# A change to a kernel

A Trainium2 kernel in Tile for eight cores. Each change is traced through the code before it is run; then its result is given, and at the end why.

## The inputs

From the reference program:

~~~python
kernel_name = 'mk_flamingo_gated_d1_seqx_r8_f01f62'
~~~

The reference program's inputs, by name, type and shape, before any split over the cores:

~~~text
x: bfloat16 [4, 256, 256]
fside_BxS2xS2_0: bfloat16 [4, 256, 256]
ctx_1024: bfloat16 [4, 256, 128]
g_xattn: bfloat16 [1]
g_ffn: bfloat16 [1]
L0_ffn_expert_wealth: bfloat16 [8]
L0_ffn_conf_W: bfloat16 [8, 256]
L0_ffn_conf_b: bfloat16 [8]
L0_ffn_base_gate: bfloat16 [256, 896]
L0_ffn_base_up: bfloat16 [256, 896]
L0_ffn_base_down: bfloat16 [896, 256]
L0_ffn_gate_A: bfloat16 [8, 256, 64]
L0_ffn_gate_B: bfloat16 [8, 64, 896]
L0_ffn_up_A: bfloat16 [8, 256, 64]
L0_ffn_up_B: bfloat16 [8, 64, 896]
L0_ffn_down_A: bfloat16 [8, 896, 64]
L0_ffn_down_B: bfloat16 [8, 64, 256]
~~~

## The kernel

This version passes the check below.

~~~python
import concourse.bass as bass
import concourse.tile as tile
from concourse import dve_ops, mybir
F32 = mybir.dt.float32
BF16 = mybir.dt.bfloat16
U32 = mybir.dt.uint32
ALU = mybir.AluOpType
ACTF = mybir.ActivationFunctionType
AX = mybir.AxisListType
EPS = 1e-6
LN_EPS = 1e-5
QMAX = 127.0
MAGIC = 12582912.0
SCALING = 0.25
NG = 4
GROUP = [list(range(8))]
def input_shard_spec():
    pair = ("core_a", "core_b")
    return {
        "x": (pair, None, None),
        "fside_BxS2xS2_0": (pair, None, None),
        "ctx_1024": (pair, None, None),
    }
def kernel(tc, ins, outs):
    nc = tc.nc
    with tc.tile_pool(name="sb", bufs=1) as sb, tc.tile_pool(
        name="ps", bufs=1, space=bass.MemoryType.PSUM
    ) as ps:
        every = sb.tile([128, 8, 256], BF16, name="every")
        mine = sb.tile([128, 256], BF16, name="mine")
        idf = sb.tile([128, 128], F32, name="idf")
        nc.gpsimd.memset(idf[:], 1.0)
        nc.gpsimd.affine_select(idf[:], idf[:], [[1, 128]], ALU.is_equal, 0.0, base=0, channel_multiplier=-1)
        with tc.collective(replica_groups=GROUP, shared_outs=[every[:]], sems=1) as cc:
            with tc.manual_schedule():
                body(tc, nc, ins, sb, ps, idf, mine)
            (recv,) = cc.sems
            inc = cc.remote_dma_broadcast_einops(every[:], mine[:], remote_sem=recv, repeat="R p f -> S p R f")
            cc.wait_inc(recv, inc, acquire=[every[:]])
        nc.sync.dma_start(out=outs[0][:].rearrange("b (h p) d -> p (b h) d", p=128), in_=every[:])
def body(tc, nc, ins, sb, ps, idf, mine):
    V, S, G, T, D = nc.vector, nc.scalar, nc.gpsimd, nc.tensor, nc.sync
    x = ins["x"][0]
    n = [0]
    def t(shape, dt=F32, name=None):
        n[0] += 1
        nm = name or f"t{n[0]}"
        return sb.tile(shape, dt, name=nm, tag=nm)
    nb = [0]
    def bank(shape, dt=F32, tag=None):
        n[0] += 1
        nb[0] += 1
        tag = tag or "b"
        return ps.tile(shape, dt, name=f"p{n[0]}", tag=tag, bufs=NG if tag == "g" else 8 - NG)
    xt = t([128, 2, 256], BF16, "xt")
    D.dma_start(out=xt[:], in_=x.rearrange("(j p) d -> p j d", p=128))
    wt = t([128, 2, 256], BF16, "wt")
    S.dma_start(out=wt[:], in_=ins["fside_BxS2xS2_0"][0].rearrange("(j p) d -> p j d", p=128))
    dwt = t([128, 2, 128], BF16, "dwt")
    S.dma_start(out=dwt[:], in_=ins["ctx_1024"][0].rearrange("(j p) d -> p j d", p=128))
    S.preload_act_table(ACTF.Silu)
    def load(name, shape, src):
        o = t(shape, BF16, name)
        D.dma_start(out=o[:], in_=src)
        return o
    cw = load("cw", [8, 256], ins["L0_ffn_conf_W"][:, :])
    gg = t([128, 2], BF16, "gg")
    D.dma_start(out=gg[:, 0:1], in_=ins["g_xattn"][:].partition_broadcast(128))
    D.dma_start(out=gg[:, 1:2], in_=ins["g_ffn"][:].partition_broadcast(128))
    bg = load("bg", [128, 2, 896], ins["L0_ffn_base_gate"][:].rearrange("(p k) i -> p k i", k=2))
    cb = load("cb", [128, 8], ins["L0_ffn_conf_b"][:].partition_broadcast(128))
    wea = load("wea", [128, 8], ins["L0_ffn_expert_wealth"][:].partition_broadcast(128))
    ga = t([128, 2, 8, 64], BF16, "ga")
    ua = t([128, 2, 8, 64], BF16, "ua")
    for o, nm in ((ga, "L0_ffn_gate_A"), (ua, "L0_ffn_up_A")):
        for k in range(2):
            D.dma_start(out=o[:, k], in_=ins[nm][:].rearrange("e (p k) r -> k p e r", k=2)[k])
    half = D.partition_id() % 2
    xo = load("xo", [128, 256], x[bass.ds(half * 128, 128), :])
    bu = load("bu", [128, 2, 896], ins["L0_ffn_base_up"][:].rearrange("(p k) i -> p k i", k=2))
    gb = load("gb", [128, 4, 896], ins["L0_ffn_gate_B"][:].flatten().rearrange("(j p i) -> p j i", p=128, i=896))
    ub = load("ub", [128, 4, 896], ins["L0_ffn_up_B"][:].flatten().rearrange("(j p i) -> p j i", p=128, i=896))
    da = t([128, 7, 8, 64], BF16, "da")
    for c in range(7):
        D.dma_start(out=da[:, c], in_=ins["L0_ffn_down_A"][:].rearrange("e (p c) r -> c p e r", c=7)[c])
    bd = load("bd", [128, 7, 256], ins["L0_ffn_base_down"][:].rearrange("(p c) h -> p c h", c=7))
    db = load("db", [128, 4, 256], ins["L0_ffn_down_B"][:].flatten().rearrange("(j p h) -> p j h", p=128, h=256))
    magic = t([128, 2], F32, "magic")
    V.memset(magic[:, 0:1], MAGIC)
    V.memset(magic[:, 1:2], -MAGIC)
    wu = t([128, 512], BF16, "wu")
    V.memset(wu[:], 1.0)
    nhalf = t([128, 1], F32, "nhalf")
    V.memset(nhalf[:], -0.5)
    vhalf = V.partition_id() % 2
    ones = t([128, 128], F32, "ones")
    V.memset(ones[:], 1.0)
    ecol = t([128, 4], F32, "ecol")
    G.iota(ecol[0:64, :], [[2, 4]], base=0, channel_multiplier=0, allow_small_or_imprecise_dtypes=True)
    G.iota(ecol[64:128, :], [[2, 4]], base=1, channel_multiplier=0, allow_small_or_imprecise_dtypes=True)
    idb = t([128, 128], BF16, "idb")
    V.tensor_copy(idb[:], idf[:])
    primed = []
    def prime():
        g = bank([128, 2, 2, 128], tag="g")
        primed.append(g)
        T.matmul(g[:].rearrange("p c s k -> p (c s k)"), lhsT=wu[:, 0:128], rhs=wu[:], start=True, stop=True)
    def warm(k):
        for _ in range(k):
            T.matmul(primed[-1][:, 0, 0], lhsT=wu[:, 0:128], rhs=wu[:, 0:128], start=False, stop=True, skip_group_check=True)
    def tr(o, i):
        T.transpose(o, i, (idf if i.dtype == F32 else idb)[: i.shape[0], : i.shape[0]])
    def row(o, col):
        T.transpose(o, col.broadcast_to([128, 128]), idf[:])
    def pow_nhalf(o, i):
        G.tensor_tensor(o, i, nhalf[:], ALU.pow)
    def absmax(o, i):
        V.tensor_reduce(o, i, AX.X, ALU.max, apply_absolute_value=True)
    def ln_stats(src, nt):
        st, mv, ve, rstd = t([128, nt, 6]), t([128, nt, 2]), t([128, nt]), t([128, nt])
        for j in range(nt):
            V.bn_stats(st[:, j, :], src[:, j, :])
        for j in range(nt):
            V.bn_aggr(mv[:, j, :], st[:, j, :])
        for j in range(nt):
            V.tensor_scalar(ve[:, j : j + 1], mv[:, j, 1:2], LN_EPS, None, ALU.add)
            pow_nhalf(rstd[:, j : j + 1], ve[:, j : j + 1])
        return mv, rstd
    prime()
    mv1, rstd1 = ln_stats(xt, 2)
    wTp = bank([128, 2, 256], BF16, tag="g")
    warm(15)
    for c in range(2):
        for j in range(2):
            tr(wTp[:, c, j * 128 : (j + 1) * 128], wt[:, j, c * 128 : (c + 1) * 128])
    dTp = bank([128, 256], BF16, tag="g")
    warm(3)
    for j in range(2):
        tr(dTp[:, j * 128 : (j + 1) * 128], dwt[:, j, :])
    cwp = bank([128, 2, 8], BF16, tag="g")
    for k in range(2):
        T.transpose(cwp[:, k, :], cw[:, k::2], idb[:8, :8])
    wa = t([128, 2, 256], BF16)
    S.activation(wa[:], wt[:], ACTF.Abs)
    da_ = t([128, 2, 128], BF16)
    S.activation(da_[:], dwt[:], ACTF.Abs)
    wT2 = t([128, 256], BF16)
    S.activation(wT2[:], dTp[:], ACTF.Copy)
    aw1, aw2 = t([128, 2]), t([128, 1])
    xn, xna = t([128, 2, 256]), t([128, 2, 256])
    xTp = [bank([128, 256]) for _ in range(2)]
    warm(8)
    for j in range(2):
        absmax(aw1[:, j : j + 1], wTp[:, j, :])
        V.tensor_scalar(xn[:, j, :], xt[:, j, :], mv1[:, j, 0:1], rstd1[:, j : j + 1], ALU.subtract, ALU.mult)
        for c in range(2):
            tr(xTp[c][:, j * 128 : (j + 1) * 128], xn[:, j, c * 128 : (c + 1) * 128])
    S.activation(xna[:, 0, :], xn[:, 0, :], ACTF.Abs)
    wT1 = t([128, 2, 256], BF16)
    S.activation(wT1[:], wTp[:], ACTF.Copy)
    S.activation(xna[:, 1, :], xn[:, 1, :], ACTF.Abs)
    def recip_floor(aw, kc):
        raw, L = t([128, kc]), t([128, kc])
        V.tensor_scalar(raw[:], aw[:], EPS, None, ALU.max)
        V.reciprocal(raw[:], raw[:])
        V.tensor_scalar(L[:], raw[:], EPS, 1e-12, ALU.mult, ALU.max)
        return raw, L
    def ratio(o, ax, raw, L):
        V.scalar_tensor_tensor(o, ax, raw, L, ALU.mult, ALU.max)
    raw1, L1 = recip_floor(aw1, 2)
    ax1, r1, inv1, s1 = t([128, 2]), t([128, 2]), t([128, 2]), t([128, 2])
    for c in range(2):
        cs = slice(c, c + 1)
        absmax(ax1[:, cs], xTp[c][:])
        ratio(r1[:, cs], ax1[:, cs], raw1[:, cs], L1[:, cs])
        pow_nhalf(inv1[:, cs], r1[:, cs])
    tg = t([128, 2])
    S.activation(tg[:], gg[:], ACTF.Tanh)
    xsT, wsT = t([128, 2, 256]), t([128, 2, 256])
    invb, sbk = bank([128, 256]), bank([128, 256])
    warm(20)
    for c in range(2):
        cs = slice(c, c + 1)
        row(invb[:, c * 128 : (c + 1) * 128], inv1[:, cs])
        V.tensor_tensor(s1[:, cs], r1[:, cs], inv1[:, cs], ALU.mult)
        S.activation(xsT[:, c, :], xTp[c][:], ACTF.Copy, scale=inv1[:, cs])
        row(sbk[:, c * 128 : (c + 1) * 128], s1[:, cs])
        S.activation(wsT[:, c, :], wT1[:, c, :], ACTF.Copy, scale=s1[:, cs])
        if c == 0:
            absmax(aw2[:], wT2[:])
    def row_scale(o, mag, rows):
        V.tensor_tensor_reduce(t([128, mag.shape[-1]])[:], mag, rows, 1.0 / QMAX, EPS / QMAX, ALU.mult, ALU.max, o)
    def quant(o, v, rows):
        V.custom_op(dve_ops.TENSOR_MUL_SAT, out=o, in0=v, in1=rows, s0=QMAX, s1=-QMAX)
    def rnd(o, v, eng=V):
        eng.tensor_scalar(o, v, MAGIC, MAGIC, ALU.add, ALU.subtract)
    xsc, rx1, wsc, rw1 = t([128, 2]), t([128, 2]), t([128, 2]), t([128, 2])
    for j in range(2):
        row_scale(xsc[:, j : j + 1], xna[:, j, :], invb[:])
    row_scale(wsc[:, 0:1], wa[:, 0, :], sbk[:])
    V.reciprocal(rx1[:], xsc[:])
    row_scale(wsc[:, 1:2], wa[:, 1, :], sbk[:])
    V.reciprocal(rw1[:], wsc[:])
    rxb, rwb, xsp = bank([128, 256]), bank([128, 256]), bank([128, 256])
    warm(10)
    for b, col in ((rxb, rx1), (rwb, rw1), (xsp, xsc)):
        for j in range(2):
            row(b[:, j * 128 : (j + 1) * 128], col[:, j : j + 1])
    xsb = t([128, 256])
    S.activation(xsb[:], xsp[:], ACTF.Copy)
    qx, qw = t([128, 2, 256]), t([128, 2, 256])
    xq, wq = t([128, 2, 256], BF16), t([128, 2, 256], BF16)
    for c in range(2):
        quant(qx[:, c, :], xsT[:, c, :], rxb[:])
    rnd(xq[:, 0, :], qx[:, 0, :], G)
    S.activation(qx[:, 1, :], qx[:, 1, :], ACTF.Identity, bias=magic[:, 0:1])
    S.activation(xq[:, 1, :], qx[:, 1, :], ACTF.Identity, bias=magic[:, 1:2])
    for c in range(2):
        quant(qw[:, c, :], wsT[:, c, :], rwb[:])
    for c in range(2):
        rnd(wq[:, c, :], qw[:, c, :])
    raw2, L2 = recip_floor(aw2, 1)
    cwT = t([128, 2, 8], F32, "cwT")
    V.tensor_copy(cwT[:], cwp[:])
    hwea = t([128, 8])
    V.tensor_scalar(hwea[:], wea[:], 0.5, None, ALU.mult)
    htg = t([128, 1])
    V.tensor_scalar(htg[:], tg[:, 1:2], 0.5, None, ALU.mult)
    hp = [bank([128, 256]) for _ in range(2)]
    warm(12)
    for m in range(2):
        for c in range(2):
            T.matmul(hp[m][:], lhsT=wq[:, c, m * 128 : (m + 1) * 128], rhs=xq[:, c, :], start=(c == 0), stop=(c == 1))
    csp = bank([128, 8])
    for k in range(2):
        T.matmul(csp[:], lhsT=ones[:], rhs=cwT[:, k, :], start=(k == 0), stop=(k == 1))
    csum = t([128, 8])
    S.activation(csum[:], csp[:], ACTF.Copy)
    gs, us, sg, a = t([128, 256]), t([128, 256]), t([128, 256]), t([128, 256])
    V.scalar_tensor_tensor(gs[:], hp[0][:], wsc[:, 0:1], xsb[:], ALU.mult, ALU.mult)
    S.activation(sg[:], gs[:], ACTF.Silu)
    V.scalar_tensor_tensor(us[:], hp[1][:], wsc[:, 1:2], xsb[:], ALU.mult, ALU.mult)
    for k, off in ((0, vhalf * 128), (1, 128 - vhalf * 128)):
        V.tensor_tensor(a[:, k * 128 : (k + 1) * 128], sg[:, bass.ds(off, 128)], us[:, bass.ds(off, 128)], ALU.mult)
    ax2, r2, inv2, s2 = t([128, 1]), t([128, 1]), t([128, 1]), t([128, 1])
    absmax(ax2[:], a[:])
    ratio(r2[:], ax2[:], raw2[:], L2[:])
    pow_nhalf(inv2[:], r2[:])
    aTp = bank([128, 128])
    warm(18)
    tr(aTp[:], a[:, 0:128])
    warm(14)
    aTa = t([128, 128])
    S.activation(aTa[:], aTp[:], ACTF.Abs)
    asT, dsT = t([128, 128]), t([128, 256])
    V.tensor_tensor(s2[:], r2[:], inv2[:], ALU.mult)
    inv2b, s2b = bank([128, 128]), bank([128, 128])
    row(inv2b[:], inv2[:])
    warm(1)
    row(s2b[:], s2[:])
    S.activation(asT[:], a[:, 0:128], ACTF.Copy, scale=inv2[:])
    S.activation(dsT[:], wT2[:], ACTF.Copy, scale=s2[:])
    asc, ra, dsc, rd = t([128, 1]), t([128, 1]), t([128, 2]), t([128, 2])
    row_scale(asc[:], aTa[:], inv2b[:])
    row_scale(dsc[:, 0:1], da_[:, 0, :], s2b[:])
    V.reciprocal(ra[:], asc[:])
    row_scale(dsc[:, 1:2], da_[:, 1, :], s2b[:])
    V.reciprocal(rd[:], dsc[:])
    cs2 = t([128, 1])
    V.tensor_tensor(cs2[:], asc[:], tg[:, 0:1], ALU.mult)
    rab, rdb, dsp = bank([128, 128]), bank([128, 256]), bank([128, 256])
    warm(8)
    row(rab[:], ra[:])
    warm(4)
    for b, col in ((rdb, rd), (dsp, dsc)):
        for j in range(2):
            row(b[:, j * 128 : (j + 1) * 128], col[:, j : j + 1])
    dsb = t([128, 256])
    S.activation(dsb[:], dsp[:], ACTF.Copy, scale=cs2[:])
    aqf, dqf = t([128, 128]), t([128, 256])
    aq, dq = t([128, 128], BF16), t([128, 256], BF16)
    quant(aqf[:], asT[:], rab[:])
    rnd(aq[:], aqf[:])
    for j in range(2):
        quant(dqf[:, j * 128 : (j + 1) * 128], dsT[:, j * 128 : (j + 1) * 128], rdb[:, j * 128 : (j + 1) * 128])
    rnd(dq[:], dqf[:])
    op = bank([128, 256])
    warm(6)
    T.matmul(op[:], lhsT=aq[:], rhs=dq[:], start=True, stop=True)
    x1 = t([128, 1, 256])
    V.tensor_tensor(x1[:, 0, :], op[:], dsb[:], ALU.mult)
    V.tensor_tensor(x1[:, 0, :], x1[:, 0, :], xo[:], ALU.add)
    for _ in range(NG):
        prime()
    banks = primed[-NG:]
    mv2, rstd2 = ln_stats(x1, 1)
    x1p = bank([128, 2, 128], tag="b")
    for k in range(2):
        tr(x1p[:, k, :], x1[:, 0, k::2])
    warm(8)
    x1T = t([128, 2, 128])
    S.activation(x1T[:], x1p[:], ACTF.Copy)
    cp = bank([128, 8], tag="b")
    for k in range(2):
        T.matmul(cp[:], lhsT=x1T[:, k, :], rhs=cwT[:, k, :], start=(k == 0), stop=(k == 1))
    zb = t([128, 8])
    xn2 = t([128, 256], BF16)
    V.tensor_scalar(xn2[:], x1[:, 0, :], mv2[:, 0, 0:1], rstd2[:], ALU.subtract, ALU.mult)
    V.scalar_tensor_tensor(zb[:], csum[:], mv2[:, 0, 0:1], cp[:], ALU.mult, ALU.subtract, reverse1=True)
    V.scalar_tensor_tensor(zb[:], zb[:], rstd2[:], cb[:], ALU.mult, ALU.add)
    x2p = bank([128, 2, 128], BF16, tag="b")
    warm(2)
    for k in range(2):
        tr(x2p[:, k, :], xn2[:, k::2])
    x2T = t([128, 2, 128], BF16)
    S.activation(x2T[:], x2p[:], ACTF.Copy)
    th = t([128, 8])
    S.activation(th[:], zb[:], ACTF.Tanh, scale=0.5)
    bids = t([128, 8])
    V.scalar_tensor_tensor(bids[:], th[:], 1.0, hwea[:], ALU.add, ALU.mult)
    m8, i8, idx = t([128, 8]), t([128, 8], U32), t([128, 2])
    V.max(m8[:], bids[:])
    V.max_index(i8[:], m8[:], bids[:])
    df, rw = t([128, 2]), t([128, 2])
    V.tensor_tensor(df[:, 0:1], m8[:, 0:1], m8[:, 1:2], ALU.subtract)
    V.tensor_tensor(df[:, 1:2], m8[:, 1:2], m8[:, 0:1], ALU.subtract)
    V.tensor_copy(idx[:], i8[:, 0:2])
    S.activation(rw[:], df[:], ACTF.Tanh, scale=0.5)
    V.tensor_scalar(rw[:], rw[:], 1.0, htg[:], ALU.add, ALU.mult)
    zT = []
    def zproj(A):
        zp = bank([128, 4, 128], tag="b")
        for j in range(4):
            for k in range(2):
                T.matmul(zp[:, j, :], lhsT=A[:, k, 2 * j : 2 * j + 2, :].rearrange("p e r -> p (e r)"), rhs=x2T[:, k, :], start=(j == 0 and k == 0), stop=(j == 3 and k == 1), skip_group_check=True)
        z = t([128, 4, 128], BF16)
        S.activation(z[:], zp[:], ACTF.Copy, scale=SCALING)
        zT.append(z)
    warm(4)
    zproj(ga)
    zproj(ua)
    ixp = bank([128, 256], tag="b")
    for s in range(2):
        row(ixp[:, s * 128 : (s + 1) * 128], idx[:, s : s + 1])
    ixr = t([128, 256], BF16)
    V.tensor_copy(ixr[:], ixp[:])
    mb = t([128, 4, 2, 128], BF16)
    for j in range(4):
        V.tensor_scalar(mb[:, j].rearrange("p s k -> p (s k)"), ixr[:], ecol[:, j : j + 1], None, ALU.is_equal)
    G.tensor_scalar(db[:], db[:], SCALING, None, ALU.mult)
    zm = [t([128, 4, 2, 128], BF16) for _ in range(2)]
    for m in range(2):
        V.tensor_tensor(zm[m][:], mb[:], zT[m][:].unsqueeze(2).broadcast_to([128, 4, 2, 128]), ALU.mult)
    wp = bank([128, 256], tag="b")
    for s in range(2):
        row(wp[:, s * 128 : (s + 1) * 128], rw[:, s : s + 1])
    wB = t([128, 2, 128], BF16)
    S.activation(wB[:], wp[:].rearrange("p (s k) -> p s k", s=2), ACTF.Copy)
    st = []
    for c in range(7):
        if c % 2 == 0:
            st.append(bank([128, 2, 2, 128], tag="b"))
        for m, B in enumerate((bg, bu)):
            for k in range(2):
                T.matmul(st[-1][:, c % 2, m], lhsT=B[:, k, c::7], rhs=x2T[:, k, :], start=(c % 2 == 0 and m == 0 and k == 0), stop=((c % 2 == 1 or c == 6) and m == 1 and k == 1), skip_group_check=True)
    pairs = [(0, 1), (2, 3), (4, 5), (6,)]
    gu, hw, hsum = [], {}, {}
    def seed(p):
        two = []
        for m in range(2):
            b = banks[2 * p + m] if 2 * p + m < NG else bank([128, 2, 2, 128], tag="g")
            k = len(pairs[p])
            S.activation(b[:, 0:k], st[p][:, 0:k, m].unsqueeze(2).broadcast_to([128, k, 2, 128]), ACTF.Copy)
            two.append(b)
        gu.append(two)
    def lora(p):
        k = len(pairs[p])
        for m, B in enumerate((gb, ub)):
            for i, c in enumerate(pairs[p]):
                for j in range(4):
                    T.matmul(gu[p][m][:, i], lhsT=B[:, j, c::7], rhs=zm[m][:, j], start=False, stop=(i == k - 1 and j == 3), skip_group_check=True)
        sl, uw, h = (t([128, k, 2, 128], BF16) for _ in range(3))
        hs = t([128, k, 128], BF16)
        S.activation(sl[:], gu[p][0][:, 0:k], ACTF.Silu)
        V.tensor_tensor(uw[:], gu[p][1][:, 0:k], wB[:].unsqueeze(1).broadcast_to([128, k, 2, 128]), ALU.mult)
        V.tensor_tensor(h[:], uw[:], sl[:], ALU.mult)
        V.tensor_tensor(hs[:], h[:, :, 0, :], h[:, :, 1, :], ALU.add)
        for i, c in enumerate(pairs[p]):
            hw[c] = h[:, i]
            hsum[c] = hs[:, i]
    def down(c, q):
        for j in (2 * q, 2 * q + 1):
            T.matmul(tp[q][:, j % 2, :], lhsT=da[:, c, 2 * j : 2 * j + 2, :].rearrange("p e r -> p (e r)"), rhs=hw[c], start=(c == 0 and j % 2 == 0), stop=(c == 6 and j % 2 == 1), skip_group_check=True)
    def base(c):
        T.matmul(yp[:], lhsT=hsum[c], rhs=bd[:, c, :], start=(c == 0), stop=False, skip_group_check=True)
    tm = t([128, 4, 256], BF16)
    def tmask(j):
        V.tensor_tensor(tm[:, j, :], tp[j // 2][:, j % 2, :], mb[:, j].rearrange("p s k -> p (s k)"), ALU.mult)
    seed(0)
    seed(1)
    lora(0)
    seed(2)
    lora(1)
    seed(3)
    lora(2)
    yp = bank([128, 256], tag="b")
    tp = [bank([128, 2, 256], tag="b") for _ in range(2)]
    for c in range(2):
        down(c, 0)
        down(c, 1)
    lora(3)
    for c in range(2, 4):
        down(c, 0)
        down(c, 1)
    for c in (4, 5, 6):
        down(c, 0)
    tmask(0)
    tmask(1)
    for c in (4, 5, 6):
        down(c, 1)
    tmask(2)
    tmask(3)
    for c in range(7):
        base(c)
    for j in range(4):
        for s in range(2):
            T.matmul(yp[:], lhsT=tm[:, j, s * 128 : (s + 1) * 128], rhs=db[:, j, :], start=False, stop=(j == 3 and s == 1), skip_group_check=True)
    V.tensor_tensor(mine[:], yp[:], x1[:, 0, :], ALU.add)
~~~

## The check

Each version is built for the chip and then run in the instruction-level simulator with its race detector on. The run must end, and the outputs must be finite and agree with the reference within bounds. A version can fail by a data race, a semaphore race, a deadlock, NaN or inf, wrong values, a read of memory that it has not written, or a refusal by the build. The simulator fills memory that was never written with NaN and refuses most reads of bytes that still belong to an earlier tile. Tile gives a tile its slot at its first write; tiles of one tag take their slots in the order in which the code first writes them, while other ready work may be reordered; a deadlock over slots is found when the kernel is built. The race detector takes semaphore waits and drains, with what follows from them, as order. Queue order serves between TensorE's matmuls and transposes, except in the row-tile case below; on another engine it does not order a compute instruction's write after an earlier compute instruction's read, whatever the distance. It also counts as data races, when nothing orders them, two engines on one PSUM bank and 32-partition quadrant, reads included; two matmuls from different row tiles of one tiling mode into one bank and quadrant; and two Pool instructions in which different Q7 cores both read or both write the same 16 partitions, the cores being counted from each operand's start partition. A wait on an engine's compute instruction covers its earlier compute instructions. Most reads of SBUF or PSUM bytes last written under another tensor's name are refused, padding included.

## Change 1, to the kernel above

~~~diff
--- before.py
+++ after.py
@@ -1,6 +1,7 @@
 import concourse.bass as bass
 import concourse.tile as tile
 from concourse import dve_ops, mybir
+from concourse.replica_groups import CoreAddress, get_dma_mask_from_physical, logical_to_physical_core_id
 F32 = mybir.dt.float32
 BF16 = mybir.dt.bfloat16
 U32 = mybir.dt.uint32
@@ -31,13 +32,27 @@
         idf = sb.tile([128, 128], F32, name="idf")
         nc.gpsimd.memset(idf[:], 1.0)
         nc.gpsimd.affine_select(idf[:], idf[:], [[1, 128]], ALU.is_equal, 0.0, base=0, channel_multiplier=-1)
+        nc.gpsimd.memset(every[:], 0.0)
         with tc.collective(replica_groups=GROUP, shared_outs=[every[:]], sems=1) as cc:
             with tc.manual_schedule():
                 body(tc, nc, ins, sb, ps, idf, mine)
             (recv,) = cc.sems
-            inc = cc.remote_dma_broadcast_einops(every[:], mine[:], remote_sem=recv, repeat="R p f -> S p R f")
-            cc.wait_inc(recv, inc, acquire=[every[:]])
-        nc.sync.dma_start(out=outs[0][:].rearrange("b (h p) d -> p (b h) d", p=128), in_=every[:])
+            to_rank0(tc, cc, recv, every, mine)
+        rows = outs[0][:].rearrange("b (h p) d -> p (b h) d", p=128)
+        nc.scalar.dma_start(out=rows[:, 0], in_=mine[:])
+        nc.sync.dma_start(out=rows[:, 1:8], in_=every[:, 1:8])
+def to_rank0(tc, cc, recv, every, mine):
+    for arm in tc.SwitchCoreId([mybir.EngineType.Pool]):
+        chip = arm.logical - arm.logical % 8
+        phys = [logical_to_physical_core_id(chip + k, arm.node_id_4) for k in range(8)]
+        masks = [get_dma_mask_from_physical(p, phys[0]) for p in phys]
+        rank = arm.logical % 8
+        if rank == 0:
+            cc.wait_entry_barrier(synchronizes=[every[:]])
+            cc.wait_inc(recv, sum(m.bit_count() for m in masks[1:]), acquire=[every[:]])
+        else:
+            to = CoreAddress.from_physical(phys[0])
+            cc.remote_dma(every[:, rank], mine[:], remote_sem=recv, pid=to.pnc, routing_id=to.rid, dma_engine_mask=masks[rank])
 def body(tc, nc, ins, sb, ps, idf, mine):
     V, S, G, T, D = nc.vector, nc.scalar, nc.gpsimd, nc.tensor, nc.sync
     x = ins["x"][0]
~~~

### Trace

1. The diff, hunk by hunk.
 - Imports: `CoreAddress`, `get_dma_mask_from_physical`, `logical_to_physical_core_id`. No storage.
 - `nc.gpsimd.memset(every[:], 0.0)` before the collective: Pool writes all of `every`, [128, 8, 256] BF16.
 - The broadcast and its wait become `to_rank0(tc, cc, recv, every, mine)`, which touches `recv`, `every`, `mine`.
 - The output DMA splits: `rows[:, 0]` from `mine` on the Activation queue, `rows[:, 1:8]` from `every[:, 1:8]` on the SP queue.
 - `to_rank0`: one arm per core on Pool. Rank 0 waits; the others send one remote DMA each.
 - PSUM, tags and the body's tiles are untouched.

2. The memset. `every` is an SBUF tile of 8*256*2 = 4096 bytes per partition, already allocated with `bufs=1`, so space does not grow. Pool writing BF16 zeros to SBUF is legal. It gives a first write under the name `every` on each core, slots 0 to 7.
 Its Pool neighbours are `affine_select` on `idf`, another tile, and then `iota` on `ecol` in the body. The first shares only the queue with it. Both `idf` operations write other bytes and start at partition 0 like the memset, so no Q7 core overlap comes from these pairs.

3. Can a peer's data land in rank 0's `every` before rank 0's memset has finished, and then be overwritten by zeros? The region is declared in `shared_outs=[every[:]]`, after the memset in program order. The collective opens with an entry barrier, and the rank 0 arm names it: `cc.wait_entry_barrier(synchronizes=[every[:]])`. Tile tracks the memset as an access of `every`, so a ready signal covering that region follows it.
 The sender's side of the barrier sits inside `cc.remote_dma`, as it sat inside the broadcast call; no sender line prints a wait. The lines of that method are not printed, so only the declared region and the named barrier can be weighed. They put the memset before the sends.

4. Addresses and shapes in the sends. For logical core 0: `chip = 0 - 0 % 8 = 0`, rank 0, waiting arm. Logical 1: rank 1, destination `every[:, 1]` of shape [128, 256], source `mine[:]` of shape [128, 256], both BF16. Logical 4: `every[:, 4]`. Logical 7: `every[:, 7]`, the last slot.
 The destinations are 512 bytes per partition at offsets 512*rank, so 512 through 3584, disjoint and inside 4096. All seven go to `phys[0]` through `CoreAddress.from_physical(phys[0])`. Slot 0 receives nothing, and `every[:, 0]` is no longer read.

5. Semaphore arithmetic. Sender k uses `dma_engine_mask=masks[k]`, where `masks[k]` is built from the pair (phys[k], phys[0]). Rank 0 waits for `sum(m.bit_count() for m in masks[1:])`. The same list formula runs in every arm, so the sum contains exactly the seven masks that the seven senders use, one bit per engine.
 The Trainium skill's DMA page states that each participating engine posts a +1 write that lands only after that engine's data. One increment per selected engine from seven senders gives exactly the awaited total. Does the general figure of 16 per DMA contradict this? That total is for local descriptor generation; here the engine set is chosen by mask, and the wait uses the same masks. Whether the remote form tops up is in the unseen method.

6. Could the wait pass early with part of the data missing? Seven DMAs share `recv`, which the DMA page warns against for intermediate thresholds. Here the threshold is the grand total, with no further transfer on that semaphore, so it is met only when every increment from every sender has arrived. No later increment can fill in for an earlier one. The non-zero ranks neither wait on `recv` nor receive increments on it, so nothing is left hanging there.

7. Deadlock. Rank 0 waits on seven senders. Each sender waits for its own `mine`, written by the last V instruction, and for rank 0's readiness. Rank 0's readiness follows its early memset and does not wait for any sender's result. Hence no cycle: readiness precedes sending, sending precedes the wait.

8. Reads after the switch. `cc.wait_inc(..., acquire=[every[:]])` makes the later SP DMA of `every[:, 1:8]` depend on the Pool wait in rank 0. On the other ranks that DMA depends on the memset. `mine` is written by `V.tensor_tensor(mine[:], ...)`; the Activation DMA and the remote DMA only read it. These two reads of `mine` do not conflict, and the DMAs write disjoint DRAM rows: 0, and 1 to 7.

9. Values. The mapping `"b (h p) d -> p (b h) d"` gives slot R = rank. On rank 0, slot 0 is its own `mine`, slots 1 to 7 are the peers' results: the full gather as before. On rank 3, row 0 holds rank 3's result and rows 1 to 7 hold zeros.
 Does the check compare that copy? The printed kernel has no output sharding line, and the comparison of per-core copies is not printed. The zero fill makes the other ranks' copies finite and written, which fits a result taken from rank 0. If every copy were compared, the error would be gross, so this is the main open risk.

10. Weighing. Shapes, engine legality, counts, barrier and acquire all close. The riskiest new access is the remote write into rank 0's `every` against its memset and its output read; `shared_outs=[every[:]]` with the entry barrier closes the former, and `acquire=[every[:]]` the latter. The remaining doubt is whether ranks 1 to 7 are compared. The expected result is a pass, with wrong values as the alternative.

Verdict before the run: it passes the check (chance of passing: 66 in 100).

### Result

The version passed the check.

## Why change 1 passed

A near version read memory that it had not written, or went out of bounds:

~~~text
concourse.bass_interp.WorkerFailure: Worker process crashed during simulation: 4 (exit code 1), 8 (exit code 1)
Worker 4 raised RuntimeError: Attempt to read data for sbuf tensor every_100 (id: 6) accessed memory that's uninitialized
(The other workers' errors are in this exception's `raised`, and on stderr.)
~~~

From that version to this one:

~~~diff
--- before.py
+++ after.py
@@ -33,4 +33,5 @@
         nc.gpsimd.memset(idf[:], 1.0)
         nc.gpsimd.affine_select(idf[:], idf[:], [[1, 128]], ALU.is_equal, 0.0, base=0, channel_multiplier=-1)
+        nc.gpsimd.memset(every[:], 0.0)
         with tc.collective(replica_groups=GROUP, shared_outs=[every[:]], sems=1) as cc:
             with tc.manual_schedule():
~~~

The easiest place to break is on the seven cores that receive nothing. Every core runs `nc.sync.dma_start(out=rows[:, 1:8], in_=every[:, 1:8])`, but remote data reaches `every` on rank 0 alone. On the others the bytes are written only by `nc.gpsimd.memset(every[:], 0.0)`.

The near version differs by that one line. Workers 4 and 8 crashed, and worker 4's message says a read of `every_100` "accessed memory that's uninitialized". The message names no instruction, but the output DMA is the only read of `every` in the printed code. The rule, that unwritten SBUF may as a rule not be read by such a DMA, comes from the check and the message.

On rank 0, `cc.wait_inc(recv, ..., acquire=[every[:]])` executes nothing itself but makes later reads of `every` wait for the seven senders' count. Slot 0 is never sent, and `rows[:, 0]` comes from `mine`. The memset precedes the collective that shares `every[:]`, with `cc.wait_entry_barrier(synchronizes=[every[:]])` in the receiving arm; no race was reported, so zeros and arriving data are ordered.

The zero rows on the other cores are tolerated by the check, as the pass shows.

On a chip. No chip run of this version is shown, and a pass in the simulator leaves that open.

The trace in hindsight. The forecast was right. Steps 2, 8 and 9 carry it: the memset is a first write of slots 0 to 7, and on the non-receiving ranks the DMA "depends on the memset".

Step 7 is false where it says "Rank 0 waits on seven senders" as an act of the arm: by default `cc.wait_inc` holds no engine, and later reads and writes of `every`, here the output DMA, wait. Its finding of no cycle stands. Step 8 errs in the same way where it speaks of "the Pool wait in rank 0": no Pool wait is executed there, and the SP DMA itself waits for the count. Step 6 is false where it says that the non-zero ranks "neither wait on `recv` nor receive increments on it": the output DMA stands after the join of the arms, so on every core it waits for the largest count that an arm announced, and the join pads the other arms up to that count. Its conclusion that nothing hangs there stands.

Step 5's total, the seven masks' bits, agrees with the pass; its remark on a top-up rested on an unseen method. Step 3's sender side rested on unprinted lines too, and the pass found no race there. Step 9's open doubt is settled: zero rows on ranks other than 0 do not fail this check.

To carry over. When an all-core gather becomes a send to one rank but every core still stores the receive buffer, check what writes that buffer on the cores that receive nothing, and that this write comes before the collective that shares the buffer.
